# A change to a kernel

A Trainium2 kernel in raw Bass. Each change is traced through the code before it is run; then its result is given, and at the end why.

## The inputs

From the reference program:

~~~python
kernel_name = 'mk_metaformer_d2_conv_nchw256_r4_e4d76e'
~~~

The reference program's inputs, by name, type and shape:

~~~text
x: float32 [8, 64, 24, 24]
L0_conv_w11: float32 [32, 64]
L0_conv_g1: float32 [32]
L0_conv_b1: float32 [32]
L0_conv_m1: float32 [32]
L0_conv_v1: float32 [32]
L0_conv_w12: float32 [64, 496]
L0_conv_g2: float32 [64]
L0_conv_b2: float32 [64]
L0_conv_m2: float32 [64]
L0_conv_v2: float32 [64]
L0_conv_wfc: float32 [64, 128]
L0_conv_bfc: float32 [64]
L0_ffn_Wr: float32 [64, 8]
L0_ffn_br: float32 [8]
L0_ffn_W1: float32 [8, 64, 128]
L0_ffn_b1: float32 [8, 128]
L0_ffn_W2: float32 [8, 128, 64]
L0_ffn_b2: float32 [8, 64]
L0_ffn_gamma: float32 [64]
L0_ffn_beta: float32 [64]
L1_conv_w: float32 [64, 64, 3, 3]
L1_ffn_Wg: float32 [64, 8]
L1_ffn_bg: float32 [8]
L1_ffn_W1: float32 [8, 64, 256]
L1_ffn_b1: float32 [8, 256]
L1_ffn_W2: float32 [8, 256, 64]
L1_ffn_b2: float32 [8, 64]
~~~

## The kernel

This version passes the check below. Parts that the changes do not touch are left out, as marked.

~~~python
from contextlib import ExitStack
import numpy as np
import concourse.bass as bass
from concourse import mybir
BATCH, CH, HT, WD = 8, 64, 24, 24
PIX = HT * WD
MID = 32
EXP = 8
F0 = 128
F1 = 256
HID = F1 // 128
PAIRS = BATCH // 2
COLS = PAIRS * PIX
BANK = 384
TILE = 128
NT = COLS // TILE
NCH = COLS // BANK
GROUPS = 2
GCH = NCH // GROUPS
GCOLS = COLS // GROUPS
GN = 2 * NT // GROUPS
PIECES = 4
PIECE = BANK // PIECES
STATS = 3
STAT = BANK // STATS
HALFPIX = PIX // 2
ROWS = HT // 2
GT = 4
GRAMS = 4
TAPS = 9
PADW = WD + 2
PADN = (HT + 2) * PADW
CAPACITY = -(-BATCH * PIX * 5 // (4 * EXP))
UNITS = EXP * HID
TEAM = 2
TEAMS = EXP // TEAM
BLOCKS = F1 // 64
# ... lines 38 to 40 left out
ALU = mybir.AluOpType
ACT = mybir.ActivationFunctionType
AX = mybir.AxisListType.X
EARLY = {
# ... lines 45 to 51 left out
LATE = {
    "conv": TAPS * CH, "wg": 32, "bg": EXP, "order": EXP, "b1": UNITS, "b2": EXP,
    "w1": EXP * F1, "w2": UNITS * CH,
}
def places(table):
    out, at = {}, 0
    for name, n in table.items():
        out[name] = (at, at + n)
        at += n
    return out, at
def chunk(c):
    return slice(c * BANK, (c + 1) * BANK)
def chunks_for(p):
    return -(-(p + 1) * PIX // BANK)
def chunks_under(q):
    return -(-(SPANS[q][0] + SPANS[q][1]) // BANK)
def images_for(c):
    return -(-(c + 1) * BANK // PIX)
def images_in(c):
    return c * BANK // PIX
def pieces(c):
    out, a = [], c * BANK
    while a < (c + 1) * BANK:
        p, y0 = a // PIX, a % PIX // WD
        ny = min(HT - y0, ((c + 1) * BANK - a) // WD)
        out.append((p, y0, ny))
        a += ny * WD
    return out
RT_SUM, RT_L1, RT_SOFT1, RT_PICKED, RT_L2, RT_IDX, RT_HOT, RT_DIFF, RT_B1, RT_WD, RT_WB, RT_WDT, RT_B2 = 1, 3, 5, 11, 12, 13, 14, 16, 17, 20, 21, 23, 24
B1_AT, WEIGHT_AT, B2_AT = 400, 416, 432
GT_LOGITS, GT_APART, GT_ALL = 1, 10, 19
GATE_PIECES = 4
GATE_PIECE = BANK // GATE_PIECES
GATES_OUT = 16 * 2 * GATE_PIECES
FAR = 3e38
SPANS = [(0, 512), (512, 512), (1024, 512), (1536, 512), (2048, 256)]
STEPS = len(SPANS) * TEAMS * BLOCKS
RING = 2
HELD = 4
BOTH_FROM = 7
GATE_LOADS = [[(0, 2), (2, 4), (4, 8)]] + [[(0, 8)]] * (len(SPANS) - 1)
LN_BANK = [[6, 7, 5, 0, 1, 6], [4, 0, 5, 6, 7, 5]]
D1_BANK = [6, 6, 6, 6, 6, 2]
X1_BANK = [6, 6, 6, 2, 0, 2]
X1_EARLY = 3
HALFBANK = BANK // 2
BATCHES = [[[0], [1, 2], [3, 4, 5]], [[0, 1, 2], [3, 4, 5]]] + [[[0, 1, 2], [3, 4, 5]]] * 3
ROWS_AT = [0, 3, 6, 6, 6]
SUMS_BANK = [[6, 7, 0], [1, 1]]
AMP_BANK = [2, 3]
Y_BANK = [4, 0]
FC_BANK = [5, 1]
SLOTS = 8
GROUP_BANK = [0, 6]
CONV_PAIR = [1, 2, 3, 3]
LOGIT_BANK = [4, 6]
def batch_of(i, c):
    return next(b for b, cs in enumerate(BATCHES[i]) if c in cs)
ROOTED = [(0, 0), (0, 1), (0, 2), (1, 0), (1, 1), (2, 1), (3, 0), (3, 1), (4, 0)]
def rooted_by(i, b):
    return len([k for k in range(b + 1) if (i, k) in ROOTED])
def sums_bank(i, b):
    return SUMS_BANK[i][b] if i < 2 else ln_bank(i, BATCHES[i][b][1])
def same_bank(i, c):
    return max([k for k in range(c) if ln_bank(i, k) == ln_bank(i, c)], default=None)
def ln_bank(i, c):
    if (i, c) == (3, 2):
        return GROUP_BANK[1]
    return LN_BANK[i][c] if i < 2 else GROUP_BANK[c // GCH] + (c % GCH + i) % 2
def second_mixture():
    at = [(q, g, b) for q in range(len(SPANS)) for g in range(TEAMS) for b in range(BLOCKS)]
    out = [("hidden", *at[n]) for n in range(2)]
    for n in range(0, STEPS, 2):
        out += [("hidden", *at[k]) for k in range(n + 2, min(n + 4, STEPS))] + [("down", *at[k]) for k in (n, n + 1)]
    return out
ORDER = {
    "PE": """
        unread 9, center 0 0, center_bias, center 0 1, root 0 0, center 0 2, center 0 3, spread 0 0, root 0 1, amplify 0, center 0 4, center 0 5, spread 0 1, spread 0 2,
        l1 0, root 0 2, amplify 1, unread 4, spread 0 3, spread 0 4, spread 0 5, l1 1, products 0 0, amplify 2, products 0 1,
        products 0 2, l1 2, products 0 3, spread_l1 0, spread_l1 1, products 1 0, amplify 3, products 1 1, products 1 2, products 1 3, products 2 0, l1 3,
        products 2 1, amplify 4, products 2 2, fc_near 0, fc 0, spread_l1 2, l1 4, products 2 3, spread_l1 3, x1 0, products 3 0, amplify 5, products 3 1, fc_near 1, fc 1, products 3 2,
        products 3 3, x1 1, products 4 0, l1 5, products 4 1, fc_near 2, fc 2, products 4 2, products 4 3, x1 2, products 5 0, products 5 1, root 1 0, fc_near 3, fc 3,
        products 5 2, fc_near 4, products 5 3, fc_near 5, spread_l1 4, spread 1 0, spread_l1 5, spread 1 1, fc 4, spread 1 2, fc 5,
        root 1 1, x1 3, x1 4, spread 1 3, spread 1 4, spread 1 5, x1 5, route_logits, warm 2, route_loads, warm 2, route_picks, warm 2, first_bias, warm 1,
        hidden0 0, weights, hidden0 2, bias, down0 0 0, hidden0 4, down0 0 1, hidden0 6, down0 1 0, hidden0 8, down0 1 1, hidden0 10, root 2 0, down0 2 0, hidden0 12, down0 2 1, spread 2 0, spread 2 1, hidden0 14, spread 2 2,
        center 3 0, center 3 1, center 3 2, down0 3 0, down0 3 1, root 3 0, unread 3, root 2 1, spread 3 0, spread 3 1, spread 3 2, conv 0,
        spread 2 3, spread 2 4, conv 1, center 4 0, spread 2 5, center 3 3, center 4 1, center 4 2, center 3 4, root 4 0, center 3 5, unread 3, root 3 1,
        spread 4 0, spread 4 1, warm 2 1, spread 4 2, mix 1, logits 0 0, logits 0 1, mix 1, logits 0 2, mix 7, spread 3 3, spread 3 4,
        spread 3 5, mix 1, conv 2, mix 2, conv 3, mix 4, center 4 3, center 4 4, mix 2, center 4 5, mix 4, root 4 1, mix 6, spread 4 3, spread 4 4,
        mix 4, spread 4 5, mix 2, logits 1 0, logits 1 1, logits 1 2, mix 126,
    """,
    "ACT": """
        constants, moments 0 0, root 0 0, moments 0 1, moments 0 2, moments 0 3, root 0 1, amplify 0, center_bias, moments 0 4, moments 0 5, root 0 2, amplify 1, l1 0, amplify 2,
        l1 1, products 0 3, fc 0, l1 2, amplify 3, products 1 3, amplify 4, l1 3, moments 1 0, products 2 3, fc 1, x1 0, amplify 5, moments 1 1, products 3 3, fc 2, x1 1,
        l1 4, moments 1 2, fc 3, products 4 3, x1 2, l1 5, root 1 0, moments 1 3, products 5 3, fc 4, fc 5, square 1 4, copy 1 4, square 1 5, copy 1 5, root 1 1,
        x1 3, x1 4, x1 5,
        router, hidden0 0, hidden0 1, hidden0 2, hidden0 3, hidden0 4, hidden0 5, hidden0 6, hidden0 7,
        hidden0 8, hidden0 9, moments 2 0, moments 2 1, moments 2 2, hidden0 10, hidden0 11, hidden0 12, hidden0 13, hidden0 14, hidden0 15, table 0,
        moments 3 0, square 3 1, square 3 2, copy 3 1, copy 3 2, moments 2 3, root 3 0, moments 2 4, moments 2 5, root 2 1, moments 4 0, square 3 3,
        moments 4 1, square 4 2, copy 4 2, copy 3 3, root 4 0, moments 3 4, moments 3 5, root 3 1, table 1, mix 3, gate 0 2, mix 7, moments 4 3, moments 4 4,
        moments 4 5, mix 10, gate 1 2, mix 60,
    """,
    "DVE": """
        constants, root 0 0, spread 0 0, root 0 1, spread 0 1, spread 0 2, l1 0, root 0 2, shifted 0, shifted 1, l1 1, shifted 2, shifted 3, spread 0 3, shifted 4,
        shifted 5, spread 0 4, l1_split 0, shifted 6, shifted 7, spread 0 5, l1 2, l1_split 1, shifted 8, shifted 9, center_fc, spread_l1 0, shifted 10, shifted 11, shifted 12, shifted 13, l1_split 2,
        shifted 14, shifted 15, shifted 16, shifted 17, shifted 18, shifted 19, shifted 20, l1 3, shifted 21, shifted 22, shifted 23, spread_l1 1,
        shifted 24, l1_split 3, shifted 25, l1 4, shifted 26, shifted 27, spread_l1 2, shifted 28, shifted 29, shifted 30, shifted 31, shifted 32, shifted 33,
        shifted 34, spread_l1 3, shifted 35, shifted 36, shifted 37, l1_split 4, shifted 38, shifted 39, shifted 40, l1 5, shifted 41, shifted 42, shifted 43, shifted 44,
        shifted 45, shifted 46, l1_split 5, shifted 47, root 1 0, spread_l1 4, spread 1 0, spread_l1 5, spread 1 1, spread 1 2, center_w2, root 1 1,
        spread 1 3, spread 1 4, spread 1 5, router, select 0 1, select 1 0, down0 0 1, select 1 1, select 2 0, down0 1 1, select 2 1, root 2 0, spread 2 0, spread 2 1, spread 2 2, down0 2 1, down0 3 1, root 3 0, spread 3 0, spread 3 1, spread 3 2, root 2 1, conv 0, spread 2 3,
        spread 2 4, conv 1, spread 2 5, root 4 0, spread 4 0, spread 4 1, spread 4 2, root 3 1, gate 0 0, gate 0 1, gate 0 2, gate 0 3, turn_all 0,
        spread 3 3, spread 3 4, spread 3 5, conv 2, mix 1, conv 3, mix 1, root 4 1, mix 1, spread 4 3, spread 4 4, spread 4 5, mix 1, gate 1 0, gate 1 1,
        gate 1 2, gate 1 3, mix 1, turn_all 1, mix 15,
    """,
}
def order(engine):
    mix = iter([step for step in second_mixture()
                if engine == "PE" or (engine == "ACT" and step[0] == "hidden")
                or (engine == "DVE" and step[0] == "down" and step[3] == BLOCKS - 1)])
    out = []
    for entry in ORDER[engine].split(","):
        name, *at = entry.split() or [""]
        at = [int(a) for a in at]
        if name == "mix":
            out += [next(mix) for _ in range(at[0])]
        elif name:
            out.append((name, *at))
    return out
def build(nc, x, early_in, mix0_in, late_in, gates_hbm, out):
# ... lines 181 to 184 left out
    with ctx:
        def sb(name, shape, dt=F32):
            return ctx.enter_context(nc.sbuf_tensor(name, shape, dt))
        def sem(name):
            return ctx.enter_context(nc.semaphore(name))
# ... lines 190 to 192 left out
        def E(name, rows=128):
            return early[0:rows, at_e[name][0]:at_e[name][1]]
        def M(name, rows=128):
            return mix0[0:rows, at_m[name][0]:at_m[name][1]]
        def L(name, rows=128):
            return late[0:rows, at_l[name][0]:at_l[name][1]]
        X = sb("X", [128, COLS])
        D = sb("D", [128, COLS])
        Q = sb("Q", [128, COLS])
        N = sb("N", [128, COLS])
# ... lines 203 to 208 left out
        fill = sb("fill", [128, 128])
        eps = sb("eps", [128, 2])
        bnw = sb("bnw", [128, 8])
        unread = sb("unread", [128, 1])
# ... lines 213 to 246 left out
        T = [gB_odd[:, COLS + c * BANK:COLS + (c + 1) * BANK] if c < X1_EARLY
# ... lines 248 to 260 left out
        PS = ctx.enter_context(nc.psum_tensor("PS", [128, 8, 512], F32))
        def pair(k, n=BANK, lo=0, hi=128):
            return PS[lo:hi, 2 * k:2 * k + 2, 0:n]
        def psum(bank):
            return PS[:, bank, 0:BANK]
        def cols(t, c):
            return t[:, chunk(c)]
        def icols(t, p, lo=0, hi=128):
            return t[lo:hi, p * PIX:(p + 1) * PIX].rearrange("p (j n) -> p j n", j=2)
        def beside(bank):
            return PS[:, bank:bank + 2, 0:HALFBANK]
        def two(t):
            return t.rearrange("p (j n) -> p j n", j=2)
        x_in = [sem(f"x_in{i}") for i in range(PAIRS)]
        first_ld, rows_ld, early_ld, mix0_ld, late_ld = sem("first_ld"), sem("rows_ld"), sem("early_ld"), sem("mix0_ld"), sem("late_ld")
        filled, still, second_x = sem("filled"), sem("still"), sem("second_x")
# ... lines 277 to 279 left out
        root = sem("root")
        rows_zero, sel_zero, sel_done = sem("rows_zero"), sem("sel_zero"), sem("sel_done")
        LN = [{k: sem(f"ln{i}_{k}") for k in
# ... lines 283 to 290 left out
        y_scaled, y_act, x1_mm, x1_part, x1_done = sem("y_scaled"), sem("y_act"), sem("x1_mm"), sem("x1_part"), sem("x1_done")
# ... lines 292 to 295 left out
        f0_mm, f0_act, f0_out, f0_res = sem("f0_mm"), sem("f0_act"), sem("f0_out"), sem("f0_res")
# ... lines 297 to 306 left out
        def down_bank(m):
            return 6 if m >= BOTH_FROM and m % 2 else 4
        def ring(n):
            return (n + 1) % RING
        def hid(n, half):
            return h2[n // 2 % 2][:, 2 * (n % 2) + half, :]
        def hidden0_pair(n):
            return (0, 1, 3)[n % 3] if n < 10 else (1, 3)[n % 2]
        ov = out.rearrange("(h p) c y z -> h c p (y z)", h=2)
        xv = x.rearrange("(h p) c y z -> p h c (y z)", h=2)
        def landed_by(n):
            return 32 * (n // SLOTS + 1)
        def shift_group(queue, landed, c, t, parts):
            n = GT * c + t
            queue.wait_ge(amp_done, 2 * c + 2)
            if n >= SLOTS:
                queue.wait_ge(gram_done, 2 * (n - SLOTS) + 2)
            for s in parts:
                d = shift_of(t, s)
                rows = MID // 2 if d == MID // 2 else MID
                queue.dma_start(moved[MID * s:MID * s + rows, n % SLOTS, :, :], amp[64 * (s // 2) + d:64 * (s // 2) + d + rows, c, :, :]).then_inc(landed[n % SLOTS], 16)
        def chosen(engine, p, k, half):
            n = 2 * (2 * p + k) + half
            return engine.value_load(picki[0:1, n:n + 1], min_val=0, max_val=EXP - 1)
        def pick_w1(engine, p, k, half):
            rows = slice(64 * half, 64 * half + 64)
            e = chosen(engine, p, k, half)
            return engine.tensor_copy(w1sel[rows, p, k, :], M("w1").rearrange("p (e f) -> p e f", e=EXP)[rows, bass.ds(e, 1), :])
        block = ctx.enter_context(nc.Block())
        @block.sync
        def _(sp):
# ... lines 338 to 344 left out
            for c in range(NCH):
                for t in range(GT):
                    shift_group(sp, moved_in, c, t, (0, 1))
            sp.wait_ge(moved_sw[(GT * NCH - 1) % SLOTS], landed_by(GT * NCH - 1))
            sp.dma_start(late[:, :], late_in).then_inc(late_ld, 16)
            def gates_to_hbm(g):
                sp.wait_ge(gT_done, g + 1)
                for half in range(2):
                    dst = gates_hbm[EXP * half:EXP * half + EXP, GCOLS * g:GCOLS * (g + 1)].rearrange("e (c k n) -> k e c n", k=GATE_PIECES, n=GATE_PIECE)
                    for k in range(GATE_PIECES):
                        src = gT[32 * k:32 * k + EXP, GCH * GATE_PIECE * half:GCH * GATE_PIECE * (half + 1)].rearrange("e (c n) -> e c n", n=GATE_PIECE)
                        sp.dma_start(dst[k], src).then_inc(gates_out[g], 16)
                sp.wait_ge(gates_out[g], GATES_OUT)
            def gates_over_channels(q):
                a, n = SPANS[q]
                for k, (e0, e1) in enumerate(GATE_LOADS[q]):
                    for half in range(2):
                        src = gates_hbm[EXP * half + e0:EXP * half + e1, a:a + n].unsqueeze(0).to_broadcast([64, e1 - e0, n])
                        sp.dma_start(gB[q % 2][64 * half:64 * half + 64, e0:e1, 0:n], src).then_inc(gB_in[q][k], 16)
            def store(q):
                a, n = SPANS[q]
                sp.wait_ge(o_add, EXP * (q + 1))
                count = 0
                for p in range(a // PIX, -(-(a + n) // PIX)):
                    lo, hi = max(a, p * PIX), min(a + n, (p + 1) * PIX)
                    for half in range(2):
                        if half == 0 or q < len(SPANS) - 1:
                            sp.dma_start(ov[half][:, p, lo - p * PIX:hi - p * PIX], X[64 * half:64 * half + 64, lo:hi]).then_inc(stored, 16)
                        count += 1
                return count
# ... lines 375 to 387 left out
        def _(pe):
            spare = [(4, filled, 1)]
            def center(i, c):
                if i == 0:
                    pe.wait_ge(first_ld, 16)
                    for p in range(images_for(c)):
                        pe.wait_ge(x_in[p], 16 if p == 1 else 32)
                    if images_for(c) > 1:
                        pe.wait_ge(second_x, 16)
                    if same_bank(0, c) is not None:
                        pe.wait_ge(LN[0]["normed"], same_bank(0, c) + 1)
                else:
                    g, k = c // GCH, c % GCH
# ... lines 401 to 406 left out
                    if k < 2 and i > 2:
                        pe.wait_ge(LN[i - 1]["normed"], GCH * g + k + 2)
                    if (i, c) == (3, 2):
                        pe.wait_ge(f0_act, 4 * PAIRS)
                    elif k == 2:
                        pe.wait_ge(LN[i]["squared"], c - 1)
# ... lines 413 to 419 left out
                else:
                    pe.matmul(psum(ln_bank(i, c)), E("center")[:, 0:128], X[:, chunk(c)], start=True, stop=True).then_inc(LN[i]["centered"], 1)
            def center_bias():
                pe.wait_ge(first_ld, 16)
                pe.matmul(PS[:, 4, 0:1], E("center")[:, 0:128], E("bfc"), start=True, stop=True).then_inc(bias_mm, 1)
            def crossed(bank, w, src, c, start, stop):
                for j in range(2):
                    for half in range(2):
                        q = slice(64 * half, 64 * half + 64)
                        o = 64 * (half ^ j)
                        a = c * BANK + j * HALFBANK
                        mm = pe.matmul(PS[o:o + 64, bank + j, 0:HALFBANK], w[q], src[q, a:a + HALFBANK], start=start, stop=stop, skip_group_check=True)
                return mm
            def unread(n):
                bank, read, count = spare[-1]
                pe.wait_ge(filled, 1)
                pe.wait_ge(read, count)
                for _ in range(n):
                    pe.matmul(PS[:, bank, BANK:BANK + 128], fill[:, :], fill[:, :], start=len(spare) == 1, stop=True, skip_group_check=True)
            def warm(n, conv_read=0):
                pe.wait_ge(filled, 1)
                pe.wait_ge(first_ld, 16)
                pe.wait_ge(x1_part, NCH)
                if conv_read:
                    pe.wait_ge(x3_done, 1)
                for _ in range(n):
                    pe.matmul(PS[:, AMP_BANK[1], 0:256], fill[:, :], early[:, 0:256], start=True, stop=True, skip_group_check=True)
            def root_(i, b):
                cs = BATCHES[i][b]
                bank = sums_bank(i, b)
                pe.wait_ge(LN[i]["squared"], cs[-1] + 1)
                if i == 2:
                    pe.wait_ge(f0_act, (10, 4 * PAIRS)[b])
                for c in cs:
                    if i not in (1, 2) and ln_bank(i, c) == bank:
                        pe.wait_ge(LN[i]["copied"], c + 1)
                if i == 1:
                    pe.wait_ge(y_scaled, (4, NCH)[b])
                mean = E("piece_mean").rearrange("p (k m) -> p k m", k=STATS)
                for k in range(STATS):
                    for j, c in enumerate(cs):
                        a = c * BANK + k * STAT
                        mm = pe.matmul(PS[32 * j:32 * j + 32, bank, BANK:BANK + STAT], mean[:, k], Q[:, a:a + STAT],
                                       start=k == 0, stop=k == STATS - 1, skip_group_check=True)
                mm.then_inc(LN[i]["summed"], 1)
            def spread(i, c):
                b = batch_of(i, c)
                cs = BATCHES[i][b]
                if (i, c) == (0, 0):
                    pe.wait_ge(rows_zero, 1)
                    pe.wait_ge(sel_done, GCH)
                pe.wait_ge(LN[i]["inverted"], b + 1)
                if i != 2:
                    pe.wait_ge(LN[i]["copied"], cs[-1] + 1)
                if (i, c) == (2, GCH):
                    pe.wait_ge(LN[3]["normed"], GCH)
                if i == 1:
                    if c < 2:
                        pe.wait_ge(y_copied, c + 5)
                    elif c == 2:
                        pe.wait_ge(y_scaled, 5)
                    elif c == 5:
                        pe.wait_ge(LN[1]["normed"], 3)
                k = same_bank(i, c)
                if k in cs:
                    pe.wait_ge(LN[i]["normed"], k + 1)
                for k in range(STATS):
                    mm = pe.matmul(PS[:, ln_bank(i, c), k * STAT:(k + 1) * STAT], stat_sel[:, cs.index(c), k],
                                   rows[:, ROWS_AT[i] + b, :], start=True, stop=True, skip_group_check=True)
                mm.then_inc(LN[i]["spread"], 1)
            def amplify(c):
                pe.wait_ge(rows_ld, 16)
                pe.wait_ge(LN[0]["normed"], c + 1)
                if c > 0:
                    pe.wait_ge(amp_done, 2 * c)
                    pe.wait_ge(l1_max, c)
                for half in range(2):
                    q = slice(64 * half, 64 * half + 64)
                    pe.matmul(psum(AMP_BANK[half]), E("w11")[q], N[q, chunk(c)], start=True, stop=True).then_inc(amp_mm, 1)
            def l1(c):
                pe.wait_ge(early_ld, 16)
                pe.wait_ge(amp_done, 2 * c + 2)
                w = E("l1_sum").rearrange("p (k m) -> p k m", k=PIECES)
                for half in range(2):
                    for k in range(PIECES):
                        mm = pe.matmul(PS[32 * k:32 * k + 32, AMP_BANK[0], BANK:BANK + PIECE], w[:, half], amp[:, c, half, k * PIECE:(k + 1) * PIECE],
                                       start=half == 0, stop=half == 1, skip_group_check=True)
                mm.then_inc(l1_mm, 1)
                if c == NCH - 1:
                    spare.append((AMP_BANK[0], l1_max, NCH))
            def products(c, t):
                pe.wait_ge(gram_done, 8 * c + 2 * t + 2)
                if t == 0 and c == 0:
                    pe.wait_ge(bias_less, 1)
                elif t == 0 and c == 1:
                    pe.wait_ge(LN[0]["normed"], 4)
                elif t == 0 and c > 1:
                    pe.wait_ge(y_copied, c - 1)
# ... lines 518 to 522 left out
                if t == GT - 1 and Y_BANK[c % 2] == spare[-1][0]:
                    spare.append((4, y_copied, c + 1))
            def spread_l1(c):
                pe.wait_ge(l1_rows, c + 1)
                if c == 0:
                    pe.wait_ge(half_done, 1)
                    pe.wait_ge(gram_done, 2 * GT)
                if c < 2:
                    pe.wait_ge(LN[0]["normed"], (3, 5)[c])
                else:
                    pe.wait_ge(y_scaled, c - 1)
                if c == NCH - 1:
                    pe.wait_ge(LN[1]["rooted"], 1)
                for k in range(PIECES):
                    mm = pe.matmul(PS[:, FC_BANK[c % 2], k * PIECE:(k + 1) * PIECE], half_sel[:, k], rl1rows[:, c % 2, :], start=True, stop=True,
                                   skip_group_check=True)
                mm.then_inc(l1_bc, 1)
            def fc_near(c):
                pe.wait_ge(fc_less, 2)
                pe.wait_ge(LN[0]["copied"], c + 1)
                if c == 0:
                    pe.wait_ge(LN[0]["normed"], NCH)
                    pe.wait_ge(gram_done, 2 * GT)
                elif c < NCH - 1:
# ... lines 547 to 549 left out
                else:
                    pe.wait_ge(l1_max, NCH)
                    pe.wait_ge(amp_done, 2 * NCH)
                crossed(D1_BANK[c], E("ident64"), D, c, True, False)
                crossed(D1_BANK[c], wfc_less[:, 1, :], N, c, False, False)
            def fc(c):
                pe.wait_ge(y_act, c + 1)
                crossed(D1_BANK[c], wfc_less[:, 0, :], yraw, c, False, True).then_inc(LN[1]["centered"], 1)
            def x1(c):
                bank = X1_BANK[c]
                if c <= X1_EARLY:
                    pe.wait_ge(LN[1]["squared"], c + 1 if c < X1_EARLY else NCH)
                    pe.wait_ge(LN[1]["copied"], c + 1 if c < X1_EARLY else NCH)
                elif c == X1_EARLY + 1:
                    pe.wait_ge(LN[1]["normed"], 2)
                    pe.wait_ge(LN[1]["rooted"], 2)
                else:
                    pe.wait_ge(x1_part, c - 1)
                w = E("wfc").rearrange("p (k o) -> p k o", k=2)
                crossed(bank, w[:, 1], N, c, True, False)
                crossed(bank, w[:, 0], yraw, c, False, True).then_inc(x1_mm, 1)
            def route_logits():
                pe.wait_ge(mix0_ld, 16)
                pe.wait_ge(rt, RT_SUM)
                for a in range(2):
                    mm = pe.matmul(PS[0:8, 4, 0:8], msum[:, a, :], M("wr"), start=a == 0, stop=a == 1)
                mm.then_inc(rt_pe, 1)
            def route_loads():
                pe.wait_ge(rt, RT_SOFT1)
                pe.matmul(PS[0:8, 4, 8:16], M("ones8", 8)[:, 0:8], r8[:, 4, :], start=True, stop=True).then_inc(rt_pe, 1)
            def route_picks():
                pe.wait_ge(rt, RT_PICKED)
                pe.matmul(PS[:, 4, 16:32], M("ones8", 8), pickd[:, 0, :, :].rearrange("p b c -> p (b c)"),
                          start=True, stop=True).then_inc(rt_pe, 1)
            def first_bias():
                pe.wait_ge(rt, RT_HOT)
                pe.matmul(PS[:, 5, B1_AT:B1_AT + 2 * BATCH], M("b1", 8), hot[:, 0, :], start=True, stop=True, skip_group_check=True).then_inc(rt_pe, 1)
            def weights():
                pe.wait_ge(rt, RT_WD)
                pe.matmul(PS[:, 5, WEIGHT_AT:WEIGHT_AT + 2 * BATCH], M("ones8", 8), pickd[:, 1, :, :].rearrange("p b c -> p (b c)"),
                          start=True, stop=True, skip_group_check=True).then_inc(rt_pe, 1)
            def bias():
                pe.wait_ge(rt, RT_WDT)
                pe.wait_ge(w2_less, 4)
                for half in range(2):
                    mm = pe.matmul(PS[64 * half:64 * half + 64, 5, B2_AT:B2_AT + PAIRS], M("b2", 8), wdT[:, PAIRS * half:PAIRS * half + PAIRS],
                                   start=True, stop=True, skip_group_check=True)
                mm.then_inc(rt_pe, 1)
            def hidden0(n):
                p, k = n // 4, n // 2 % 2
                if n % 2:
                    return
                pe.wait_ge(first_w1, 1)
                pe.wait_ge(sel_w1, 2 * (2 * p + k) + 1)
                pe.wait_ge(LN[1]["normed"], chunks_for(p))
                same = [m for m in range(n) for half in range(2) if hidden0_pair(m) == hidden0_pair(n + half)]
                if same:
                    pe.wait_ge(f0_act, same[-1] + 1)
                if n < 8:
                    pe.wait_ge(LN[1]["normed"], NCH)
                    pe.wait_ge(x1_part, NCH)
                for j in range(2):
                    a = p * PIX + j * HALFPIX
# ... lines 613 to 618 left out
                if n == 0:
                    spare.append((4, rt, RT_IDX))
            def down0(p, k):
                pe.wait_ge(f0_act, 4 * p + 2 * k + 2)
                if p < PAIRS - 1:
                    pe.wait_ge(sel_w2, 2 * (2 * p + k) + 2)
# ... lines 625 to 639 left out
                if k == 1:
                    spare.append((4, f0_res, p + 1))
            def conv(p):
                pe.wait_ge(late_ld, 16)
                pe.wait_ge(LN[3]["normed"], chunks_for(p))
                if p == 0:
                    pe.wait_ge(f0_act, 4 * PAIRS)
                elif p == 1:
                    pe.wait_ge(f0_res, PAIRS)
                elif p == 2:
                    pe.wait_ge(LN[3]["normed"], NCH)
                else:
                    pe.wait_ge(x3_done, p)
# ... lines 653 to 666 left out
            def logits(g, k):
                pe.wait_ge(late_ld, 16)
                pe.wait_ge(x3_done, PAIRS // GROUPS * (g + 1))
                pe.wait_ge(LN[4]["normed"], GCH * (g + 1) if g else k + 1)
                for half in range(2):
                    at = slice(64 * half, 64 * half + 64)
                    for n in range(GATE_PIECES):
                        a = (GCH * g + k) * BANK + n * GATE_PIECE
                        mm = pe.matmul(PS[32 * n:32 * n + 32, LOGIT_BANK[g] + half, k * GATE_PIECE:(k + 1) * GATE_PIECE], L("wg")[at],
                                       N[at, a:a + GATE_PIECE], start=True, stop=True, skip_group_check=True)
                if k == GCH - 1:
                    mm.then_inc(lg_mm, 1)
            def hidden(q, g, b):
                n = (TEAMS * q + g) * BLOCKS + b
                a, w = SPANS[q]
                pe.wait_ge(late_ld, 16)
                pe.wait_ge(LN[4]["normed"], chunks_under(q))
                if n < RING:
                    pe.wait_ge(x3_done, PAIRS // GROUPS)
                    if n == 1:
                        pe.wait_ge(LN[4]["normed"], GCH)
                else:
                    pe.wait_ge(f1_act, n - RING + 1)
# ... lines 690 to 701 left out
                if b == 0:
                    last = [k for k in range(m) if down_bank(k) == down_bank(m)]
                    if last:
                        pe.wait_ge(o_mul, TEAM * (last[-1] + 1))
                    elif m == 0:
                        pe.wait_ge(x3_done, PAIRS // GROUPS)
                        pe.wait_ge(gt, GT_LOGITS)
                    else:
                        pe.wait_ge(gt, GT_ALL + GT_LOGITS)
                u = (BLOCKS * g + b) * CH
                for r in range(TEAM):
                    rows = slice(64 * r, 64 * r + 64)
                    for half in range(2):
                        mm = pe.matmul(PS[64 * half:64 * half + 64, down_bank(m) + r, 0:w], L("w2")[rows, u:u + CH],
                                       hid(n, half)[rows, 0:w], start=b == 0, stop=b == BLOCKS - 1, skip_group_check=True)
                mm.then_inc(f1_out, 1)
            part = {"center": center, "root": root_, "spread": spread, "amplify": amplify, "l1": l1,
                    "products": products, "spread_l1": spread_l1, "fc": fc, "fc_near": fc_near, "x1": x1, "center_bias": center_bias, "route_logits": route_logits, "route_loads": route_loads,
                    "route_picks": route_picks, "first_bias": first_bias, "weights": weights, "bias": bias, "unread": unread, "warm": warm, "hidden0": hidden0,
                    "down0": down0, "conv": conv, "logits": logits, "hidden": hidden,
                    "down": down}
            for name, *at in order("PE"):
                if name in part:
                    part[name](*at)
        @block.scalar
        def _(act):
            def load_table(function):
                act.activation(unread[:, :], eps[:, 0:1], function)
            def constants():
                for p in range(PAIRS):
                    act.dma_start(X[64:128, p * PIX:(p + 1) * PIX], xv[p, 1]).then_inc(x_in[p], 16)
                act.wait_ge(epsset, 1)
                load_table(ACT.Sqrt)
                act.wait_ge(first_ld, 16)
                act.activation(bnw[:, 0:1], E("bn1")[:, 3:4], ACT.Sqrt, bias=eps[:, 1:2]).then_inc(bn_a, 1)
                act.activation(bnw[:, 4:5], E("bn2")[:, 3:4], ACT.Sqrt, bias=eps[:, 1:2]).then_inc(bn_a, 1)
            def moments(i, c):
                if i == 2:
                    act.wait_ge(f0_res, images_for(c))
                    act.activation(cols(Q, c), cols(D, c), ACT.Square).then_inc(LN[2]["squared"], 1)
                    return
                square(i, c)
                copy(i, c)
            def square(i, c):
                act.wait_ge(LN[i]["centered"], c + 1)
                if i == 1:
                    act.activation(two(cols(Q, c)), beside(D1_BANK[c]), ACT.Square, bias=bfc_less[:, 0:1]).then_inc(LN[1]["squared"], 1)
                    return
                act.activation(cols(Q, c), psum(ln_bank(i, c)), ACT.Square).then_inc(LN[i]["squared"], 1)
            def copy(i, c):
                act.wait_ge(LN[i]["centered"], c + 1)
                if i == 1:
                    act.activation(two(cols(D, c)), beside(D1_BANK[c]), ACT.Identity, bias=bfc_less[:, 0:1]).then_inc(LN[1]["copied"], 1)
                    return
                act.activation(cols(D, c), psum(ln_bank(i, c)), ACT.Copy).then_inc(LN[i]["copied"], 1)
            def root_(i, b):
                n = 32 * len(BATCHES[i][b])
                e = 0 if i in (0, 3) else 1
                act.wait_ge(LN[i]["summed"], b + 1)
                act.activation(roots[0:n, ROWS_AT[i] + b, :], PS[0:n, sums_bank(i, b), BANK:BANK + STAT], ACT.Sqrt,
                               bias=eps[0:n, e:e + 1]).then_inc(LN[i]["rooted"], 1)
                if (i, b) == (1, 1):
                    load_table(ACT.Exp)
            def center_bias():
                act.wait_ge(bias_mm, 1)
                act.activation(bfc_less[:, :], PS[:, 4, 0:1], ACT.Copy).then_inc(bias_less, 1)
                act.wait_ge(bias_less, 1)
            def x1(c):
                act.wait_ge(x1_mm, c + 1)
                act.activation(two(T[c]), beside(X1_BANK[c]), ACT.Identity, bias=E("bfc")).then_inc(x1_part, 1)
            def table(function):
                load_table((ACT.Sqrt, ACT.Gelu)[function])
            def amplify(c):
                act.wait_ge(fold, 2)
                for half in range(2):
                    act.wait_ge(amp_mm, 2 * c + half + 1)
                    act.activation(amp[:, c, half, :], psum(AMP_BANK[half]), ACT.Relu, bias=bnw[:, 3:4],
                                   scale=bnw[:, 2:3]).then_inc(amp_done, 1)
            def l1(c):
                act.wait_ge(l1_inv, c + 1)
                act.activation(rl1sq[:, c % 2, :], rl1sq[:, c % 2, :], ACT.Square).then_inc(l1_sq, 1)
                act.wait_ge(l1_sq, c + 1)
                if c > 0:
                    act.wait_ge(l1_rows, c)
                act.activation(rl1high[:, :], rl1sq[:, c % 2, :], ACT.Copy, scale=E("stat_low")).then_inc(l1_high, 1)
            def products(c, t):
                if t == GT - 1:
                    act.wait_ge(y_mm, GT * (c + 1))
                    act.activation(cols(yraw, c), psum(Y_BANK[c % 2]), ACT.Copy).then_inc(y_copied, 1)
            def fc(c):
                act.wait_ge(y_scaled, c + 1)
                act.activation(cols(yraw, c), cols(yraw, c), ACT.Relu, bias=bnw[:, 7:8], scale=bnw[:, 6:7]).then_inc(y_act, 1)
            def router():
                act.wait_ge(rt, RT_L1)
                act.activation(r8[:, 3, :], r8[:, 0, :], ACT.Exp, bias=r8[:, 1, 0:1], accum_out=r8[:, 2, 0:1]).then_inc(rt_act, 1)
                act.wait_ge(rt, RT_L2)
                act.activation(r8[:, 7, :], r8[:, 6, :], ACT.Exp, accum_out=r8[:, 2, 1:2]).then_inc(rt_act, 1)
                load_table(ACT.Gelu)
                act.wait_ge(rt, RT_DIFF)
                act.activation(r8[:, 12, 1:2], r8[:, 12, 0:1], ACT.Tanh, scale=0.5).then_inc(rt_act, 1)
            def hidden0(n):
                p, k, half = n // 4, n // 2 % 2, n % 2
                act.wait_ge(f0_mm, n + 1)
                act.wait_ge(rt, RT_B1)
                if n >= 4:
                    act.wait_ge(f0_out, 2 * (p - 1) + k + 1)
                n_of = 2 * (PAIRS * half + p) + k
                act.activation(two(h0[:, 2 * k + half, :]), pair(hidden0_pair(n), HALFPIX), ACT.Gelu,
                               bias=b1sel[:, n_of:n_of + 1]).then_inc(f0_act, 1)
            def gate(g, k):
                if k == 2:
                    act.wait_ge(gt, GT_ALL * g + GT_APART)
                    act.activation(apart[:, 1, :], apart[:, 0, :], ACT.Tanh, scale=0.5).then_inc(gt_act, 1)
            def hidden(q, g, b):
                n = (TEAMS * q + g) * BLOCKS + b
                w = SPANS[q][1]
                act.wait_ge(late_ld, 16)
                if n < HELD:
                    act.wait_ge(f0_out, 2 * PAIRS)
                else:
                    act.wait_ge(f1_out, n - HELD + 1)
                act.wait_ge(f1_mm, n + 1)
                act.activation(h2[n // 2 % 2][:, 2 * (n % 2):2 * (n % 2) + 2, 0:w], pair(ring(n), w), ACT.Gelu,
                               bias=L("b1")[:, BLOCKS * g + b:BLOCKS * g + b + 1]).then_inc(f1_act, 1)
            part = {"constants": constants, "moments": moments, "square": square, "copy": copy, "root": root_, "table": table,
                    "amplify": amplify, "l1": l1,
# ... lines 828 to 890 left out
            def then(ins, s=rt):
                ins.then_inc(s, 1)
                step[s.name] = step.get(s.name, 0) + 1
                ve.wait_ge(s, step[s.name])
# ... lines 895 to 907 left out
            def root_(i, b):
                n = 32 * len(BATCHES[i][b])
                y = roots[0:n, ROWS_AT[i] + b, :]
                if (i, b) in ROOTED:
                    ve.wait_ge(LN[i]["rooted"], rooted_by(i, b))
                    then(ve.reciprocal(y, y), root)
                    high_and_low(i, b, n, y)
                    return
                ve.wait_ge(LN[i]["summed"], b + 1)
                src = PS[0:32 * GCH, sums_bank(i, b), BANK:BANK + STAT]
                then(ve.tensor_scalar(vary[:, :], src, 1e-6 if i == 3 else 1e-5, 64 / 9, ALU.add, ALU.mult), root)
                then(ve.tensor_scalar(y.bitcast(I32), vary[:, :].bitcast(I32), -0.5, float(0x5F3759DF), ALU.mult, ALU.add), root)
                then(ve.tensor_tensor(work[:, :], y, y, ALU.mult), root)
                then(ve.scalar_tensor_tensor(out=work[:, :], in0=work[:, :], scalar=-0.5, in1=vary[:, :],
                                             op0=ALU.mult, op1=ALU.mult), root)
                then(ve.scalar_tensor_tensor(out=y, in0=work[:, :], scalar=1.5, in1=y, op0=ALU.add, op1=ALU.mult), root)
                then(ve.tensor_tensor(work[:, :], y, y, ALU.mult), root)
                then(ve.tensor_tensor(work[:, :], work[:, :], vary[:, :], ALU.mult), root)
                then(ve.scalar_tensor_tensor(out=work[:, :], in0=work[:, :], scalar=-10 / 3, in1=work[:, :],
                                             op0=ALU.add, op1=ALU.mult), root)
                then(ve.scalar_tensor_tensor(out=y, in0=work[:, :], scalar=5.0, in1=y, op0=ALU.add, op1=ALU.mult), root)
                high_and_low(i, b, n, y)
            def high_and_low(i, b, n, y):
                then(ve.tensor_scalar(high[0:n], y, E("stat_low")[0:n], None, ALU.mult), root)
                ve.tensor_tensor(rows[0:n, ROWS_AT[i] + b, :], y, high[0:n].bitcast(F32), ALU.subtract).then_inc(LN[i]["inverted"], 1)
# ... lines 933 to 961 left out
                    ve.tensor_tensor(cols(N, c), psum(ln_bank(i, c)), cols(D, c), ALU.mult).then_inc(LN[i]["normed"], 1)
            def l1(c):
                ve.wait_ge(l1_mm, c + 1)
                if c > 0:
                    ve.wait_ge(l1_inv, c)
                if c > 1:
                    ve.wait_ge(l1_bc, c - 1)
                ve.tensor_scalar(rl1[:, :], PS[0:32 * PIECES, AMP_BANK[0], BANK:BANK + PIECE], 1e-12, None, ALU.max).then_inc(l1_max, 1)
                ve.wait_ge(l1_max, c + 1)
                q = rl1sq[:, c % 2, :]
                ve.reciprocal(q, rl1[:, :]).then_inc(l1_inv, 1)
            def l1_split(c):
                ve.wait_ge(l1_high, c + 1)
                if c > 1:
                    ve.wait_ge(l1_bc, c - 1)
                ve.tensor_tensor(rl1rows[:, c % 2, :], rl1sq[:, c % 2, :], rl1high[:, :].bitcast(F32), ALU.subtract).then_inc(l1_rows, 1)
            def shifted(n):
                c, t, half = n // 8, n // 2 % 4, n % 2
                k = GT * c + t
                ve.wait_ge(amp_done, 2 * c + 2)
                ve.wait_ge(moved_in[k % SLOTS], landed_by(k))
                ve.wait_ge(moved_sw[k % SLOTS], landed_by(k))
                src = moved[:, k % SLOTS, half, :]
                if k >= GRAMS:
                    ve.wait_ge(y_mm, k - GRAMS + 1)
                ve.tensor_tensor(gram[:, 2 * (k % GRAMS) + half, :], src, amp[:, c, half, :],
                                 ALU.mult).then_inc(gram_done, 1)
            def spread_l1(c):
                ve.wait_ge(y_copied, c + 1)
                ve.wait_ge(l1_bc, c + 1)
                ve.tensor_tensor(cols(yraw, c), psum(FC_BANK[c % 2]), cols(yraw, c), ALU.mult).then_inc(y_scaled, 1)
            def center_fc():
                ve.wait_ge(early_ld, 16)
                w = E("wfc").rearrange("p (k o) -> p k o", k=2)
                ve.tensor_reduce(fcsum[:, :], w, AX, ALU.add).then_inc(fc_less, 1)
                ve.wait_ge(fc_less, 1)
                ve.scalar_tensor_tensor(out=wfc_less[:, :, :], in0=fcsum[:, :].unsqueeze(2).to_broadcast([128, 2, CH]), scalar=-1.0 / CH,
                                        in1=w, op0=ALU.mult, op1=ALU.add).then_inc(fc_less, 1)
            def center_w2():
                ve.wait_ge(mix0_ld, 16)
                w2 = M("w2").rearrange("p (e n) -> p e n", e=EXP)
                ve.tensor_reduce(w2sum[:, 0:EXP], w2, AX, ALU.add).then_inc(w2_less, 1)
                ve.tensor_reduce(w2sum[0:8, EXP:EXP + 1], M("b2", 8), AX, ALU.add).then_inc(w2_less, 1)
                ve.wait_ge(w2_less, 2)
                ve.scalar_tensor_tensor(out=w2, in0=w2sum[:, 0:EXP].unsqueeze(2).to_broadcast([128, EXP, CH]), scalar=-1.0 / CH,
                                        in1=w2, op0=ALU.mult, op1=ALU.add).then_inc(w2_less, 1)
                ve.scalar_tensor_tensor(out=M("b2", 8), in0=w2sum[0:8, EXP:EXP + 1].to_broadcast([8, CH]), scalar=-1.0 / CH,
                                        in1=M("b2", 8), op0=ALU.mult, op1=ALU.add).then_inc(w2_less, 1)
# ... lines 1010 to 1069 left out
            def pick_w2(p, k, half, e):
                b = PAIRS * half + p
                w2 = M("w2").rearrange("p (e n) -> p e n", e=EXP)
                ve.tensor_scalar(w2sel[:, b, k, :], w2[:, bass.ds(e, 1), :], pickb[:, 2 * b + k:2 * b + k + 1], None, ALU.mult).then_inc(sel_w2, 1)
            def select(p, k):
                for half in range(2):
                    pick_w2(p, k, half, chosen(ve, p, k, half))
            def down0(p, k):
                if k == 1:
                    ve.wait_ge(f0_out, 2 * p + 2)
                    ve.scalar_tensor_tensor(out=icols(D, p), in0=pair(2, HALFPIX), scalar=b2sel[:, p:p + 1],
                                            in1=icols(N1, p), op0=ALU.add, op1=ALU.add).then_inc(f0_res, 1)
            def conv(p):
                ve.wait_ge(conv_mm, p + 1)
                for j in range(2):
                    a = p * PIX + j * HALFPIX
                    for lo, hi in ([(0, 128)], [(0, 64), (64, 128)])[j]:
                        o = 64 * j - lo if j else 0
                        last = ve.scalar_tensor_tensor(out=X[lo:hi, a:a + HALFPIX], in0=PS[o:o + hi - lo, 2 * CONV_PAIR[p] + j, 0:HALFPIX],
                                                       scalar=1.0 / TAPS, in1=X[lo:hi, a:a + HALFPIX], op0=ALU.mult, op1=ALU.add)
                last.then_inc(x3_done, 1)
# ... lines 1091 to 1132 left out
            def turn_all(g):
                ve.transpose(gT[:, :], gw_wide[:, :]).then_inc(gT_done, 1)
                ve.wait_ge(gT_done, g + 1)
# ... lines 1136 to 1161 left out
def halves(a):
    return np.concatenate([a, a], axis=0)
def column(v):
    return np.reshape(v, (-1, 1))
def blockdiag(a):
    out = np.zeros((128, 128), np.float32)
    out[0:64, 0:64] = a
    out[64:128, 64:128] = a
    return out
def pack(table, parts):
    at, n = places(table)
    out = np.zeros((128, n), np.float32)
    for name, (a, b) in at.items():
        part = np.asarray(parts[name])
        part = part.reshape(part.shape[0], -1)
        out[0:part.shape[0], a:b] = part
    return out
def shift_of(t, s):
    return GT * t + s + 1
def gram_weights(w12):
    first, second = np.triu_indices(MID, k=1)
    number = np.zeros((MID, MID), np.int64)
    number[first, second] = np.arange(len(first))
    out = np.zeros((128, GT, CH), np.float32)
    for t in range(GT):
        for s in range(4):
            d = shift_of(t, s)
            for i in range(MID if d < MID // 2 else MID // 2):
                j = (i + d) % MID
                out[MID * s + i, t] = w12[:, number[min(i, j), max(i, j)]]
    return out
# ... lines 1193 to 1249 left out
def kernel(**inputs):
    import concourse.bacc as bacc
    from concourse.bass_utils import run_bass_kernel_spmd
    v = {name: np.asarray(a) for name, a in inputs.items()}
    early, mix0, late = packed(v)
    arrays = {"x_in": np.ascontiguousarray(v["x"]), "early_in": early, "mix0_in": mix0, "late_in": late}
    nc = bacc.Bacc("TRN2", target_bir_lowering=False, num_devices=1)
    aps = [nc.dram_tensor(name, a.shape, F32, kind="ExternalInput").ap() for name, a in arrays.items()]
    out = nc.dram_tensor("out", (BATCH, CH, HT, WD), F32, kind="ExternalOutput").ap()
    gates_hbm = nc.dram_tensor("gates_hbm", (2 * EXP, COLS), F32, kind="Internal").ap()
    build(nc, *aps, gates_hbm, out)
    return run_bass_kernel_spmd(nc, [arrays], core_ids=[0]).results[0]["out"]
~~~

## The check

Each version is built for the chip and then run in the instruction-level simulator with its race detector on. The run must end, and the outputs must be finite and agree with the reference within bounds. A version can fail by a data race, a semaphore race, a deadlock, NaN or inf, wrong values, a read of memory that it has not written, or a refusal by the build. The simulator fills memory that was never written with NaN and refuses most reads of bytes that still belong to an earlier tile. The race detector takes semaphore waits and drains, with what follows from them, as order. Queue order serves between TensorE's matmuls and transposes, except in the row-tile case below; on another engine it does not order a compute instruction's write after an earlier compute instruction's read, whatever the distance. It also counts as data races, when nothing orders them, two engines on one PSUM bank and 32-partition quadrant, reads included; two matmuls from different row tiles of one tiling mode into one bank and quadrant; and two Pool instructions in which different Q7 cores both read or both write the same 16 partitions, the cores being counted from each operand's start partition. A wait on an engine's compute instruction covers its earlier compute instructions. Most reads of SBUF or PSUM bytes last written under another tensor's name are refused, padding included.

## Change 1, to the kernel above

~~~diff
--- before.py
+++ after.py
@@ -111,7 +111,7 @@
 def rooted_by(i, b):
     return len([k for k in range(b + 1) if (i, k) in ROOTED])
 def sums_bank(i, b):
-    return SUMS_BANK[i][b] if i < 2 else ln_bank(i, BATCHES[i][b][1])
+    return SUMS_BANK[i][b] if i < 2 else ln_bank(i, BATCHES[i][b][(i, b) != (3, 0)])
 def same_bank(i, c):
     return max([k for k in range(c) if ln_bank(i, k) == ln_bank(i, c)], default=None)
 def ln_bank(i, c):
@@ -131,11 +131,11 @@
         products 0 2, l1 2, products 0 3, spread_l1 0, spread_l1 1, products 1 0, amplify 3, products 1 1, products 1 2, products 1 3, products 2 0, l1 3,
         products 2 1, amplify 4, products 2 2, fc_near 0, fc 0, spread_l1 2, l1 4, products 2 3, spread_l1 3, x1 0, products 3 0, amplify 5, products 3 1, fc_near 1, fc 1, products 3 2,
         products 3 3, x1 1, products 4 0, l1 5, products 4 1, fc_near 2, fc 2, products 4 2, products 4 3, x1 2, products 5 0, products 5 1, root 1 0, fc_near 3, fc 3,
-        products 5 2, fc_near 4, products 5 3, fc_near 5, spread_l1 4, spread 1 0, spread_l1 5, spread 1 1, fc 4, spread 1 2, fc 5,
-        root 1 1, x1 3, x1 4, spread 1 3, spread 1 4, spread 1 5, x1 5, route_logits, warm 2, route_loads, warm 2, route_picks, warm 2, first_bias, warm 1,
+        products 5 2, fc_near 4, products 5 3, fc_near 5, spread_l1 4, spread 1 0, spread_l1 5, spread 1 1, fc 4, spread 1 2, fc 5, between 0 3,
+        root 1 1, x1 3, x1 4, between 1 2, spread 1 3, spread 1 4, spread 1 5, x1 5, between 1 3, route_logits, warm 2, route_loads, warm 2, route_picks, warm 2, first_bias, warm 1,
         hidden0 0, weights, hidden0 2, bias, down0 0 0, hidden0 4, down0 0 1, hidden0 6, down0 1 0, hidden0 8, down0 1 1, hidden0 10, root 2 0, down0 2 0, hidden0 12, down0 2 1, spread 2 0, spread 2 1, hidden0 14, spread 2 2,
-        center 3 0, center 3 1, center 3 2, down0 3 0, down0 3 1, root 3 0, unread 3, root 2 1, spread 3 0, spread 3 1, spread 3 2, conv 0,
-        spread 2 3, spread 2 4, conv 1, center 4 0, spread 2 5, center 3 3, center 4 1, center 4 2, center 3 4, root 4 0, center 3 5, unread 3, root 3 1,
+        down0 3 0, center 3 0, center 3 1, center 3 2, unread 2, root 3 0, down0 3 1, unread 4, spread 3 0, spread 3 1, spread 3 2, conv 0,
+        root 2 1, conv 1, spread 2 3, spread 2 4, center 4 0, spread 2 5, center 4 1, center 4 2, unread 3, root 4 0, center 3 3, center 3 4, center 3 5, root 3 1,
         spread 4 0, spread 4 1, warm 2 1, spread 4 2, mix 1, logits 0 0, logits 0 1, mix 1, logits 0 2, mix 7, spread 3 3, spread 3 4,
         spread 3 5, mix 1, conv 2, mix 2, conv 3, mix 4, center 4 3, center 4 4, mix 2, center 4 5, mix 4, root 4 1, mix 6, spread 4 3, spread 4 4,
         mix 4, spread 4 5, mix 2, logits 1 0, logits 1 1, logits 1 2, mix 126,
@@ -147,8 +147,8 @@
         x1 3, x1 4, x1 5,
         router, hidden0 0, hidden0 1, hidden0 2, hidden0 3, hidden0 4, hidden0 5, hidden0 6, hidden0 7,
         hidden0 8, hidden0 9, moments 2 0, moments 2 1, moments 2 2, hidden0 10, hidden0 11, hidden0 12, hidden0 13, hidden0 14, hidden0 15, table 0,
-        moments 3 0, square 3 1, square 3 2, copy 3 1, copy 3 2, moments 2 3, root 3 0, moments 2 4, moments 2 5, root 2 1, moments 4 0, square 3 3,
-        moments 4 1, square 4 2, copy 4 2, copy 3 3, root 4 0, moments 3 4, moments 3 5, root 3 1, table 1, mix 3, gate 0 2, mix 7, moments 4 3, moments 4 4,
+        moments 3 0, square 3 1, square 3 2, root 3 0, copy 3 1, copy 3 2, moments 2 3, moments 2 4, moments 2 5, root 2 1, moments 4 0,
+        moments 4 1, square 4 2, copy 4 2, root 4 0, moments 3 3, moments 3 4, moments 3 5, root 3 1, table 1, mix 3, gate 0 2, mix 7, moments 4 3, moments 4 4,
         moments 4 5, mix 10, gate 1 2, mix 60,
     """,
     "DVE": """
@@ -158,8 +158,8 @@
         shifted 24, l1_split 3, shifted 25, l1 4, shifted 26, shifted 27, spread_l1 2, shifted 28, shifted 29, shifted 30, shifted 31, shifted 32, shifted 33,
         shifted 34, spread_l1 3, shifted 35, shifted 36, shifted 37, l1_split 4, shifted 38, shifted 39, shifted 40, l1 5, shifted 41, shifted 42, shifted 43, shifted 44,
         shifted 45, shifted 46, l1_split 5, shifted 47, root 1 0, spread_l1 4, spread 1 0, spread_l1 5, spread 1 1, spread 1 2, center_w2, root 1 1,
-        spread 1 3, spread 1 4, spread 1 5, router, select 0 1, select 1 0, down0 0 1, select 1 1, select 2 0, down0 1 1, select 2 1, root 2 0, spread 2 0, spread 2 1, spread 2 2, down0 2 1, down0 3 1, root 3 0, spread 3 0, spread 3 1, spread 3 2, root 2 1, conv 0, spread 2 3,
-        spread 2 4, conv 1, spread 2 5, root 4 0, spread 4 0, spread 4 1, spread 4 2, root 3 1, gate 0 0, gate 0 1, gate 0 2, gate 0 3, turn_all 0,
+        spread 1 3, spread 1 4, spread 1 5, router, select 0 1, select 1 0, down0 0 1, select 1 1, select 2 0, down0 1 1, select 2 1, root 2 0, down0 2 1, spread 2 0, spread 2 1, spread 2 2, root 3 0, spread 3 0, spread 3 1, spread 3 2, down0 3 1, conv 0, root 2 1,
+        conv 1, spread 2 3, spread 2 4, spread 2 5, root 4 0, spread 4 0, spread 4 1, spread 4 2, root 3 1, gate 0 0, gate 0 1, gate 0 2, gate 0 3, turn_all 0,
         spread 3 3, spread 3 4, spread 3 5, conv 2, mix 1, conv 3, mix 1, root 4 1, mix 1, spread 4 3, spread 4 4, spread 4 5, mix 1, gate 1 0, gate 1 1,
         gate 1 2, gate 1 3, mix 1, turn_all 1, mix 15,
     """,
@@ -436,6 +436,15 @@
                 pe.wait_ge(read, count)
                 for _ in range(n):
                     pe.matmul(PS[:, bank, BANK:BANK + 128], fill[:, :], fill[:, :], start=len(spare) == 1, stop=True, skip_group_check=True)
+            def between(b, n):
+                pe.wait_ge(filled, 1)
+                pe.wait_ge(y_scaled, NCH)
+                if b == 0:
+                    pe.wait_ge(LN[1]["rooted"], rooted_by(1, 0))
+                else:
+                    pe.wait_ge(LN[1]["normed"], GCH)
+                for _ in range(n):
+                    pe.matmul(PS[:, (SUMS_BANK[1][0], LN_BANK[1][0])[b], BANK:BANK + 128], fill[:, :], fill[:, :], start=True, stop=True, skip_group_check=True)
             def warm(n, conv_read=0):
                 pe.wait_ge(filled, 1)
                 pe.wait_ge(first_ld, 16)
@@ -717,7 +726,7 @@
                 mm.then_inc(f1_out, 1)
             part = {"center": center, "root": root_, "spread": spread, "amplify": amplify, "l1": l1,
                     "products": products, "spread_l1": spread_l1, "fc": fc, "fc_near": fc_near, "x1": x1, "center_bias": center_bias, "route_logits": route_logits, "route_loads": route_loads,
-                    "route_picks": route_picks, "first_bias": first_bias, "weights": weights, "bias": bias, "unread": unread, "warm": warm, "hidden0": hidden0,
+                    "route_picks": route_picks, "first_bias": first_bias, "weights": weights, "bias": bias, "unread": unread, "between": between, "warm": warm, "hidden0": hidden0,
                     "down0": down0, "conv": conv, "logits": logits, "hidden": hidden,
                     "down": down}
             for name, *at in order("PE"):
~~~

### Trace

1. The diff, hunk by hunk.
 - `sums_bank`: index `(i, b) != (3, 0)`. Only (3, 0) moves, from `ln_bank(3, 1)` to `ln_bank(3, 0)`.
 - PE order, layer-1 part: `between 0 3`, `between 1 2` and `between 1 3` are added (banks 1 and 4, columns 384:512).
 - PE order, later part: `down0 3 0` goes before `center 3 0`. `unread 2` goes before `root 3 0`. `down0 3 1, unread 4` come between `root 3 0` and `spread 3 0`. `root 2 1` goes after `conv 0`. `center 3 3..5` go after `root 4 0`.
 - ACT order: `root 3 0` goes before `copy 3 1`, and `square 3 3` and `copy 3 3` become `moments 3 3` after `root 4 0`.
 - DVE order: `down0 2 1` goes before `spread 2 0`, `down0 3 1` goes after `spread 3 2`, and `root 2 1` goes after `conv 0`.
 - New PE function `between`, plus its table entry.

2. Constants: COLS = 4·576 = 2304, NCH = 6, GCH = 3. By `ln_bank`, i=2 gives banks 0,1,0,6,7,6; i=3 gives 1,0,6,7,6,7; i=4 gives 0,1,0,6,7,6. So `sums_bank(3, 0)` goes from 0 to 1. In PE `root_`, the loop `if i not in (1, 2) and ln_bank(i, c) == bank` now matches c=0 and waits `copied >= 1` together with `squared >= 3`. Bank 1 is read by square 3 0 and copy 3 0, and both are covered. ACT root 3 0 reads bank 1 after `summed >= 1`.

3. Does copy 3 1 on ACT, now after root 3 0, meet a PE write? It reads bank 0, while the sums are in bank 1. PE spread 3 0..2 (banks 1, 0, 6) waits for `copied >= cs[-1] + 1` = 3 and `inverted >= 1`. The latter follows ACT's root read through `LN[3]["rooted"]`, so the bank move is ordered.

4. `between 0 3`: bank `SUMS_BANK[1][0]` = 1, start=True. The last reads of bank 1 before it are spread_l1 5 on DVE (`FC_BANK[1]` = 1), covered by `y_scaled >= 6`, and ACT root 1 0, covered by `rooted >= rooted_by(1, 0)` = 1. Do those waits stall? DVE has `root 1 0, spread_l1 4, spread 1 0, spread_l1 5` and needs only PE `spread_l1 5`, issued earlier. No accumulation group is open in bank 1, and root 1 1 starts its own. `fill` is written before `filled`, which is waited on. Closed.

5. `between 1 2` and `between 1 3`: bank `LN_BANK[1][0]` = 4. `normed >= 3` covers DVE's read of spread 1 0 in bank 4. On DVE, spread 1 2 comes before root 1 1, and PE `spread 1 2` comes before `between 1`. `yraw` copies out of bank 4 lie before `y_scaled >= 6`. `route_logits` later starts its own group in columns 0:8. Closed.

6. Layer-2 order. DVE `down0 2 1` waits `f0_out >= 6`, from PE `down0 2 1`, which PE issues before `spread 2 0`. That PE step needs `f0_act >= 12`. ACT hidden0 10 and 11 follow moments 2 0..2, which need `f0_res >= 2`, given by DVE `down0 1 1`. No cycle. Then DVE runs spread 2 0..2, so `LN[2]["normed"]` reaches 3 and centers 3 0 and 3 1 (2 and 3) can pass. Center 3 2 needs `f0_act >= 16`, that is hidden0 15 on ACT, which can run.

7. `unread 2` stands after `down0 3 0`. `spare[-1]` is what `down0 2 1` appended, `(4, f0_res, 3)`. DVE `down0 2 1` is already behind it, so `f0_res >= 3` is met. The matmuls have start=False (len(spare) > 1), so they clear no written-bits of the open down0 3 group in bank 4, and columns 384:512 are apart from 0:288. PE `root 3 0` follows. This step closes.

8. PE next has `down0 3 1, unread 4, spread 3 0`. `down0(3, 1)` waits `f0_act >= 4 * p + 2 * k + 2` = 16, which is met. The function ends with `if k == 1:` `spare.append((4, f0_res, p + 1))`, so `spare[-1]` = `(4, f0_res, 4)`. `unread` does `bank, read, count = spare[-1]` and `pe.wait_ge(read, count)`: PE waits for `f0_res >= 4` before anything after it, spread 3 0 included.

9. Who raises `f0_res` to 4? DVE `down0(p, k)` with k == 1: `.then_inc(f0_res, 1)`, once per p. Entries 0 1, 1 1 and 2 1 give 3. The fourth is DVE `down0 3 1`, now placed as `root 3 0, spread 3 0, spread 3 1, spread 3 2, down0 3 1`. In the old order it stood before `root 3 0`, and the old `unread 3` could pass.

10. Can DVE reach `down0 3 1` while PE is held? DVE root 3 0 is in ROOTED and gets `rooted >= 1` from ACT, whose summed input PE root 3 0 already issued, so it passes. DVE spread 3 0 multiplies `psum(ln_bank(i, c))` = bank 1 by D. Part of the DVE spread body is left out. The product needs PE's broadcast, signalled by `mm.then_inc(LN[i]["spread"], 1)`, and PE spread 3 0 is behind `unread 4`. Each engine's own program executes its waits in order, so nothing behind the blocked wait is issued.

11. The cycle: PE `unread 4` waits `f0_res >= 4`, given by DVE `down0 3 1`. That is behind DVE spread 3 0, which waits for the LN[3] spread. That comes from PE spread 3 0, behind `unread 4`. Could ACT break it? ACT increments no `f0_res`; its own `moments 2 4` waits `f0_res >= images_for(4)` = 4 and stops too.

12. Could the DVE spread run without the wait? Then it would read bank 1 unordered against PE, which the passing order of `spread 3 0` could not survive under the detector. The wait therefore follows from the printed increment and read.

13. Remaining places, briefly. PE root 2 1 sums in bank 7 (`ln_bank(2, 4)`), whose hidden0 reads are covered by `f0_act >= 16`. Spread 2 3 waits `LN[3]["normed"] >= 3`, covering bank 6. Conv 1 waits `f0_res >= 4`, behind DVE down0 3 1, which DVE would have reached. Center 3 3 and 3 4 wait `LN[2]["normed"]` 5 and 6, met after spread 2 5. Center 3 5 waits `LN[3]["squared"] >= 4`; the lines after that wait are left out. ACT root 4 0 now precedes moments 3 3, matching PE's root 4 0 before center 3 3. None of these is reached first.

14. Forecast: the bank move and the `between` matmuls close, but the `unread 4` wait on `f0_res >= 4` forms a PE–DVE cycle on every schedule. The run should stop in a deadlock around the layer-3 spreads.

Verdict before the run: it deadlocks (chance of passing: 4 in 100).

### Result

The version deadlocked.

~~~text
DeadlockException: Deadlock detected!
simulate(): machine quiescent with 33 timeline(s) still parked — deadlock:
  core 0 I-150: parked on SemWait { wait: SyncWait { sync_type: semaphore, id: 218, ant_name: Some("gT_done"), wait_mode: sem_ge_imm, wait_value: Some(1), wait_reg: None }, receive_overhead_ns: 0 }
  core 0 I-2615: parked on SemWait { wait: SyncWait { sync_type: semaphore, id: 209, ant_name: Some("f0_res"), wait_mode: sem_ge_imm, wait_value: Some(4), wait_reg: None }, receive_overhead_ns: 8 }
  core 0 I-4231: parked on SemWait { wait: SyncWait { sync_type: semaphore, id: 150, ant_name: Some("ln3_spread"), wait_mode: sem_ge_imm, wait_value: Some(1), wait_reg: None }, receive_overhead_ns: 11 }
[cut]
~~~

## Trying a fix

Steps 8 to 11 found this fault. In the message I-2615 waits for `f0_res` 4, which is `unread 4`, and I-4231 waits for `ln3_spread` 1, which is DVE `spread 3 0`; the rest is cut. Standing before `down0 3 1`, `unread 4` takes `spare[-1]` with count 3.

~~~diff
--- before.py
+++ after.py
@@ -135,5 +135,5 @@
         root 1 1, x1 3, x1 4, between 1 2, spread 1 3, spread 1 4, spread 1 5, x1 5, between 1 3, route_logits, warm 2, route_loads, warm 2, route_picks, warm 2, first_bias, warm 1,
         hidden0 0, weights, hidden0 2, bias, down0 0 0, hidden0 4, down0 0 1, hidden0 6, down0 1 0, hidden0 8, down0 1 1, hidden0 10, root 2 0, down0 2 0, hidden0 12, down0 2 1, spread 2 0, spread 2 1, hidden0 14, spread 2 2,
-        down0 3 0, center 3 0, center 3 1, center 3 2, unread 2, root 3 0, down0 3 1, unread 4, spread 3 0, spread 3 1, spread 3 2, conv 0,
+        down0 3 0, center 3 0, center 3 1, center 3 2, unread 2, root 3 0, unread 4, down0 3 1, spread 3 0, spread 3 1, spread 3 2, conv 0,
         root 2 1, conv 1, spread 2 3, spread 2 4, center 4 0, spread 2 5, center 4 1, center 4 2, unread 3, root 4 0, center 3 3, center 3 4, center 3 5, root 3 1,
         spread 4 0, spread 4 1, warm 2 1, spread 4 2, mix 1, logits 0 0, logits 0 1, mix 1, logits 0 2, mix 7, spread 3 3, spread 3 4,
~~~

`unread 4` now waits for `f0_res` 3, already awaited by `unread 2`, so PE reaches `spread 3 0` and DVE can go on to `down0 3 1`. Its matmuls keep start=False beside the open group in bank 4, and DVE's read follows them through `f0_out`. The later `unread 3` is covered for `conv 1` by `spread 2 5`, which waits for LN[2] normed 4. The left-out bodies of spread and center remain the risk, since the first run never reached the reordered steps after this point. Chance of passing: 84 in 100.

The patched version passed the check.

The run confirms that the moved `unread 4` no longer blocks PE and that the reordered rest passes; the patched version was not run on a chip. It cures the fault and keeps the change, except that the four matmuls no longer stand between `down0 3 1` and `spread 3 0`. The try says I-2615 "is `unread 4`". The message names no engine, and ACT's `moments 2 4` waits for the same count. No hunk was tested alone.

## Why change 1 failed

The deciding rule comes from the code: each engine meets its waits in program order, and a wait cannot pass if its only producer is behind the waiter's own later output. Before the change, DVE's `down0 3 1` stood before its `root 3 0` and needed only matmuls that PE had issued ahead of `unread 3`. A chip would hang too, since the Trainium skill on debugging hangs names an unsatisfiable set of semaphore waits as a cause (not run).

The trace in hindsight. The forecast was right, by the true cause. Steps 8 to 11 decided it.

Step 4 overstates: DVE "needs only PE `spread_l1 5`". DVE's `spread 1 0` stands before its `spread_l1 5` and needs PE's `spread 1 0` too. That is also issued before `between 0 3`, so the step's conclusion holds.

Steps 10 and 12 rested on the left-out start of DVE's spread and inferred its wait. The message prints a wait on `ln3_spread`, which settles that doubt. The patched version keeps the bank move and the `between` matmuls, so steps 2, 3 and 5 and the conclusion of step 4 are borne out in the simulator only.

To carry over. When a step that raises a semaphore is moved later on one engine, and a wait takes its count from state such as `spare[-1]`, evaluate that count at the new place and check that the last increment does not lie behind something the waiting engine has yet to issue.
